# A change to a kernel

A Trainium2 kernel in raw Bass. Each change is traced through the code before it is run; then its result is given, and at the end why.

## The inputs

From the reference program:

~~~python
kernel_name = 'mk_cond_seq_d2_seqx_r4_787b85'
~~~

The reference program's inputs, by name, type and shape:

~~~text
x: float32 [2, 1024, 288]
cond_1152: float32 [2, 288]
L0_cond_W_qkv: float32 [288, 864]
L0_cond_b_qkv: float32 [864]
L0_cond_W_proj: float32 [288, 288]
L0_cond_b_proj: float32 [288]
L0_cond_W_fc1: float32 [288, 1152]
L0_cond_b_fc1: float32 [1152]
L0_cond_W_fc2: float32 [1152, 288]
L0_cond_b_fc2: float32 [288]
L0_cond_W_ada: float32 [288, 1728]
L0_cond_b_ada: float32 [1728]
L1_cond_w_adaln: float32 [288, 1728]
L1_cond_b_adaln: float32 [1728]
L1_cond_w_qkv: float32 [288, 864]
L1_cond_b_qkv: float32 [864]
L1_cond_w_proj: float32 [288, 288]
L1_cond_b_proj: float32 [288]
L1_cond_w_gate: float32 [288, 4]
L1_cond_w1: float32 [4, 288, 1152]
L1_cond_b1: float32 [4, 1152]
L1_cond_w2: float32 [4, 1152, 288]
L1_cond_b2: float32 [4, 288]
~~~

## The kernel

This version passes the check below. Parts that the changes do not touch are left out, as marked.

~~~python
from contextlib import ExitStack
import concourse.bass as bass
from concourse import mybir
ACT = mybir.ActivationFunctionType
ALU = mybir.AluOpType
AX_X = mybir.AxisListType.X
F32 = mybir.dt.float32
F32R = mybir.dt.float32r
BF16 = mybir.dt.bfloat16
ds = bass.ds
P = 128
B, SEQ, C, H = 2, 1024, 288, 16
D = C // H
FF = 4 * C
E = 4
TOKENS = B * SEQ
TILES = TOKENS // P
FULL = C // P
REST = C - FULL * P
KC = FULL + 1
NF = FF // P
BLK = 512
TPB = BLK // P
# ... lines 24 to 29 stand in the diff
GROUPS = B * GPB
KT = SEQ // P
PARTS = ((0, 0), (1, 0), (0, 1))
I32 = mybir.dt.int32
# ... lines 34 to 37 left out
TOP_K = 2
EBLOCKS = TOP_K * TOKENS // EBLK + E - 1
DEAD_BLOCKS = EBLOCKS - TOP_K * TOKENS // EBLK
# ... lines 41 to 45 left out
W_LO = slice(REST, 2 * REST)
H_LO = slice(2 * REST, STACK)
# ... lines 48 to 52 left out
Q_TERMS, K_TERMS = (0, 0, 1), (0, 1, 0)
ROWS = len(Q_TERMS) * D
LANES = P // 2
PAIRS = HG // 2
# ... lines 57 to 74 left out
def row(ap, n):
    return ap.rearrange("(o c) -> o c", o=1).broadcast_to([n, ap.shape[0]])
def scopes(nc, ctx, stage, extra=()):
    def sb(name, shape, dt):
        return ctx.enter_context(nc.sbuf_tensor(f"{stage}_{name}", shape, dt))
    def banks(name, n, width=1):
        shape = [P, 512] if width == 1 else [P, width, 512]
        return [ctx.enter_context(nc.psum_tensor(f"{stage}_{name}{i}", shape, F32)) for i in range(n)]
    sems = list(extra)
    @ctx.callback
    def _():
        nc.clear_and_free_semaphores(sems)
        nc.all_engine_barrier()
    def sem(name):
# ... lines 89 to 94 stand in the diff
AW = 6 * C // NA
MOD_PARTS = (0, 1, 3, 4)
def ada_rows(nc, ps, sc, w, j, n):
    r = CK + 1 if j == 0 else CK
    return nc.tensor.matmul(ps[32 * n:32 * n + B, 0:AW], sc[0:r, j, :], w[0:r, j, n * AW:(n + 1) * AW],
                            start=(j == 0), stop=(j == NK - 1), tile_position=(0, 32 * n))
def ada_columns(nc, T, psT, arow, n):
    for j, (c0, r) in enumerate(CHUNK):
        at = slice((j * 4 + n) * B, (j * 4 + n + 1) * B)
        a0 = MOD_PARTS[n] * C + c0
        if j < FULL:
            last = nc.tensor.transpose(psT[0:P, at], arow[:, a0:a0 + P], T.ident[0:B, 0:B])
            continue
        for m in range(len(PARTS)):
            last = nc.tensor.matmul(psT[m * REST:(m + 1) * REST, at], arow[:, a0:a0 + REST], T.ident[0:B, 0:B],
                                    start=True, stop=True, tile_position=(0, m * REST))
    return last
def ada_modulation(nc, T, l, psT):
    for j, (_, r) in enumerate(CHUNK):
        last = nc.vector.tensor_tensor(T.mod[l][0:r, :, j], psT[0:r, j * 4 * B:(j + 1) * 4 * B].rearrange(
            "p (n b) -> p n b", n=4), T.plus[0:r], ALU.add)
# ... lines 116 to 119 left out
class FirstNorm:
# ... lines 121 to 136 left out
    def variance(self, nc, dve):
# ... lines 138 to 142 left out
        nc.vector.tensor_scalar(self.veps[:], self.mv[:, :, 1], EPS, None, ALU.add).then_inc(self.var_ready, 1)
# ... lines 144 to 157 left out
def modulation(nc, T, x, cond, W):
    with ExitStack() as ctx:
        sb, banks, sem = scopes(nc, ctx, "ada")
# ... lines 161 to 164 left out
        arow = sb("ada_rows0", [B, 6 * C], F32)
# ... lines 166 to 182 left out
        rows_ready = sem("rows_ready")
        rows_out = sem("rows_out")
# ... lines 185 to 190 left out
        def _(sp):
# ... lines 192 to 198 left out
            sp.dma_start(T.X[:, TPB:TILES, 0:C], tiles[:, TPB:TILES, :]).then_inc(T.x_rest_in, 16)
            sp.wait_ge(w_qkv_in, 16 * CHUNK_LOADS)
        @block.gpsimd
        def _(pool):
            nc.gpsimd.memset(T.ident[:], 0.0).then_inc(ident0, 1)
# ... lines 204 to 218 left out
            nc.gpsimd.tensor_copy(T.sel_parts[:], both[:]).then_inc(sel_ready, 1)
            pool.wait_ge(sel_ready, 4)
        @block.scalar
        def _(act):
# ... lines 223 to 225 left out
            act.wait_ge(rows_ready, 1)
            for n in range(NA // 2, NA):
                nc.scalar.activation(arow[:, n * AW:(n + 1) * AW], ps[32 * n:32 * n + B, 0:AW], ACT.Copy
                                     ).then_inc(rows_out, 1)
            F.root(nc, act)
            F.apply(nc, act, T.X)
            for n, (part, b) in enumerate(gates):
                act.wait_ge(gate_ready, n + 1)
                nc.scalar.activation(T.gate[0][:, part // 3, b, :], psG[n][:, 0:C], ACT.Copy).then_inc(gate_out, 1)
        @block.vector
        def _(dve):
# ... lines 237 to 248 left out
            dve.wait_ge(rows_ready, 1)
            for n in range(NA // 2):
                nc.vector.tensor_copy(arow[:, n * AW:(n + 1) * AW], ps[32 * n:32 * n + B, 0:AW]).then_inc(rows_out, 1)
# ... lines 252 to 256 left out
        def _(pe):
# ... lines 258 to 263 left out
            last.then_inc(rows_ready, 1)
            pe.wait_ge(rows_out, NA)
# ... lines 266 to 272 left out
def wait_alone(eng, sem, value, passed):
    eng.wait_ge(sem, value)
    eng.sem_inc(passed, 1)
class Steps:
    def __init__(self, sem):
        self.sem, self.n = sem, 0
# ... lines 279 to 302 left out
def norm_variance(nc, dve, N, X, i):
    for t in range(TPB):
        last = nc.vector.bn_stats(N.stats[:, t, :], X[:, ds(i * TPB + t, 1), 0:C].rearrange("p o c -> p (o c)"))
# ... lines 306 to 308 left out
        last = nc.vector.bn_aggr(N.mv[:, t, :], N.stats[:, t, :])
    last.then_inc(N.steps, 1)
    dve.wait_ge(N.steps, i * 3 + 2)
    nc.vector.tensor_scalar(N.veps[:], N.mv[:, :, 1], EPS, None, ALU.add).then_inc(N.var_ready, 1)
# ... lines 313 to 323 left out
        last = nc.scalar.activation(N.xn[:, t, :], x, ACT.Identity, scale=N.rstd[:, t:t + 1], bias=N.shift[:, t:t + 1])
    last.then_inc(N.xn_ready, 1)
def norm_transposes(nc, pe, N, T, psT, i, xn=None):
# ... lines 327 to 342 left out
def norm_modulate(nc, act, N, mod, which, psT, b, hT, i):
    def high(j):
        act.wait_ge(N.h_ready, (i + 1) * KC + j + 1)
        nc.scalar.activation(hT(*part_places(j)[0]), N.h[0:CHUNK[j][1], j, :], ACT.Copy).then_inc(N.hi_ready, 1)
    for j, (_, r) in enumerate(CHUNK):
# ... lines 348 to 358 left out
        (hi, _), (lo, rows) = part_places(j)
# ... lines 360 to 364 left out
def split_high(nc, w, f32, whi):
    for j, (_, r) in enumerate(CHUNK):
        hi = HI + j if j < FULL else STK
        nc.scalar.activation(w[0:r, hi, :], f32[0:r, j, :], ACT.Copy).then_inc(whi, 1)
# ... lines 369 to 392 left out
        self.nc, self.T, self.pieces, self.raw, self.wparts = nc, T, pieces, raw, wparts
# ... lines 394 to 413 left out
        nc, T, raw, n = self.nc, self.T, self.raw, self.next
# ... lines 415 to 424 left out
        at, lo = (W_LO, 0) if strips else (slice(0, P), 1)
# ... lines 426 to 447 left out
def qkv_stage(nc, T, l, W, pieces, later=None):
    with ExitStack() as ctx:
        sb, banks, sem = scopes(nc, ctx, f"qkv{l}")
# ... lines 451 to 461 left out
        psV = banks("v", 2)
# ... lines 463 to 497 left out
        def _(pool):
# ... lines 499 to 505 left out
            nc.gpsimd.memset(T.KS0[:].bitcast(F32), 1.0).then_inc(v_filled, 1)
# ... lines 507 to 517 left out
        def _(act):
            act.sem_inc(N.h_ready, KC)
            for c in range(QK_CHUNKS):
                act.sem_inc(stored[c], 16 * stores[c])
            act.sem_inc(N.std_ready, 1)
# ... lines 523 to 540 left out
        def _(dve):
            dve.sem_inc(v_out, 2)
            dve.sem_inc(N.parts_ready, KC)
            dve.sem_inc(N.steps, 3)
            dve.sem_inc(N.var_ready, 1)
            dve.sem_inc(N.shift_ready, 1)
# ... lines 547 to 551 left out
            def body(i, more):
                if more:
                    norm_variance(nc, dve, N, T.X, i + 1)
                for c in range(QK_CHUNKS):
                    r = chunk_rows(c)
                    dve.wait_ge(high_ready, i * QK_CHUNKS + c + 1)
                    nc.vector.scalar_tensor_tensor(out=parts[c][0:r, 1, :], in0=psQ[c % QK_BANKS][0:r, :],
                                                   scalar=bqk[0:r, c:c + 1], in1=parts[c][0:r, 0, :].bitcast(F32),
                                                   op0=ALU.add, op1=ALU.subtract
# ... lines 561 to 564 left out
                for t in range(TPB):
# ... lines 566 to 568 left out
                    nc.vector.tensor_tensor(dst, psV[t % 2][:, 0:C].rearrange("p (g j d) -> p g j d", g=GPB, j=HG),
                                            bv[:].rearrange("p (g j d) -> p g j d", g=GPB, j=HG),
                                            ALU.add).then_inc(v_out, 1)
                    if more and t == 2:
                        norm_low(nc, dve, N, hT_of(i + 1), i + 1)
            over_blocks(dve, body)
        @block.tensor
# ... lines 576 to 582 stand in the diff
                for c in range(QK_CHUNKS):
                    r = chunk_rows(c)
                    c0 = c * CHUNK_HEADS * D
                    if c >= QK_BANKS:
                        pe.wait_ge(low_ready, i * QK_CHUNKS + c - QK_BANKS + 1)
                    for n, (ws, hs, rows) in enumerate(PASSES):
                        if c == 0 and n % len(PARTS) == 0:
                            pe.wait_ge(N.parts_ready, (i + 1) * KC + n // len(PARTS) + 1)
                        last = nc.tensor.matmul(psQ[c % QK_BANKS][0:r, :], w[0:rows, ws, c0:c0 + r], hT[0:rows, hs, at:at + BLK],
# ... lines 592 to 595 left out
                for t in range(TPB):
                    pe.wait_ge(v_out, i * TPB + t + 1)
                    for n, (ws, hs, rows) in enumerate(PASSES):
                        last = nc.tensor.matmul(psV[t % 2][:, 0:C], hT[0:rows, hs, at + t * P:at + (t + 1) * P],
# ... lines 600 to 605 left out
UNITS = HG * TPB
PER_STEP = UNITS // KT
AHEAD = 6
TURN_LEAD, COPY_LAG, RECIP_LAG, SPREAD_LAG = 3, 1, 4, 7
def unit_at(q):
    span, n = divmod(q, UNITS)
    i, p, t = 1 - n % 2, n // 2 // TPB, n // 2 % TPB
    return span // HALVES, span % HALVES, i, p, t
def units_of(st):
    first = UNITS + AHEAD + PER_STEP * st
# ... lines 616 to 620 left out
    span, rest = divmod(st + TURN_LEAD, KT)
    return span if rest == 0 and 0 < span < SPANS else None
def span_behind(st, lag):
    span, rest = divmod(st - lag, KT)
    return span - 1 if rest == 0 and span > 0 else None
def ring_counts():
    n, maxima, turned, divided = 0, {}, {}, {}
    for q in range(UNITS + AHEAD):
        n += 1
        if q == UNITS - 1:
            maxima[0] = n
        if q == UNITS + 1:
            n += 1
            turned[0] = n
    for st in range(STEPS):
        for q in units_of(st):
            n += 1
            if q % UNITS == UNITS - 1:
                maxima[q // UNITS] = n
# ... lines 640 to 647 left out
def attention_stage(nc, T, l, W, pieces):
    with ExitStack() as ctx:
        early = l == 0
        sb, banks, sem = scopes(nc, ctx, f"att{l}", T.stored + ([T.x_rest_in, T.ada_in] if early else []))
        QS = [T.QS0] + [sb(f"QS{s}", [P, HALVES, PAIRS, BLK], F32R) for s in range(1, SLOTS)]
        KS = [T.KS0] + [sb(f"KS{s}", [P, PAIRS, SEQ], F32R) for s in range(1, SLOTS)]
        PR = [sb(f"probs{s}", [P, HG, BLK], F32) for s in range(2)]
        negm = [sb(f"neg_max{half}", [P, UNITS], F32) for half in range(HALVES)]
        mrow = sb("neg_max_rows", [UNITS, 2, P], F32R)
        OZ = [sb(f"OZ{s}", [P, BLK], F32) for s in range(HALVES)]
        sums = [sb(f"sums{s}", [P, HG * BLK // P], F32) for s in range(HALVES)]
# ... lines 659 to 665 stand in the diff
        else:
            wgate = sb("w_gate_rows", [P, C, E], F32)
            G = sb("router_rows", [P, B, C, E], F32)
            prod = sb("router_products", [P, C, E], F32)
        psS = banks("scores", 3)
        psM = banks("for_max", 2, 2)
        psO = banks("out", 1)[0]
# ... lines 673 to 678 left out
        ring_ready = sem("ring_ready")
        ring_read = sem("ring_read")
# ... lines 681 to 687 left out
        last_inverse = sem("last_inverted")
# ... lines 689 to 692 left out
        rows_ready = sem("rows_ready")
        rows_out = sem("rows_out")
        cols_ready = sem("cols_ready")
        cols_out = sem("cols_out")
# ... lines 697 to 702 stand in the diff
        ROWS_AT, COLUMNS_AT, MOD_AT = (1, 3, 5), 8, 13
        maxima, turned, divided = ring_counts()
        def score_bank(st, n):
            if st < TAIL or n < 3:
                return psS[(HG * min(st, TAIL) + n) % 3][:]
            return psM[st % 2][:, 1, :]
        block = ctx.enter_context(nc.Block())
        @block.sync
        def _(sp):
            def store_max(span):
                g, half = divmod(span, HALVES)
                sp.wait_ge(ring_read, turned[span])
                for i in range(2):
                    for e in range(2):
                        at = i * LANES + ROWS + e
                        sp.dma_start(QS[g % SLOTS][at:at + 1, half, :, :].bitcast(F32),
                                     mrow[i * UNITS // 2:(i + 1) * UNITS // 2, e, :].bitcast(F32)
                                     ).then_inc(m_loaded[half], 16)
            def turn_sums(span):
                g, half = divmod(span, HALVES)
                rows = slice(D, P, 32)
# ... lines 724 to 728 left out
                for e in range(2):
                    sp.dma_start(RR[half][slice(D + e, P, 32), :].bitcast(F32), inv[half][:, e, :].bitcast(F32)
                                 ).then_inc(inv_in[half], 16)
            if early:
                sp.wait_ge(rows_out, NA)
                sp.dma_start(T.ada_scr, arow[:, 0:6 * C]).then_inc(row_stored, 16)
                sp.wait_ge(row_stored, 16)
                for dst, part in spread_rows:
                    src = T.ada_scr[:, part * C:(part + 1) * C].rearrange("(o b) c -> o b c", o=1)
                    sp.dma_start(dst, src.broadcast_to([P, B, C])).then_inc(wide_in, 16)
# ... lines 739 to 753 left out
        def _(pool):
# ... lines 755 to 819 left out
            for g in range(1, GROUPS):
# ... lines 821 to 825 left out
                if g == SLOTS - 1:
                    if early:
                        pool.wait_ge(wide_in, 16 * len(spread_rows))
                        nc.gpsimd.tensor_scalar(T.mrow[:, 1], T.mrow[:, 1], 1.0, None, ALU.add).then_inc(plus_added, 1)
                    pool.wait_ge(wp_in, 16 * (H + 1))
                    for b in reversed(range(B)):
                        nc.gpsimd.tensor_tensor(T.wp[:, b, :, 0:C], T.wp[:, 0, :, 0:C],
                                                T.gate[l][:, 0, b:b + 1, :].broadcast_to([P, GPB, C]), ALU.mult
# ... lines 834 to 837 left out
            if early:
# ... lines 839 to 841 left out
        @block.scalar
        def _(act):
            def finish(span):
                act.wait_ge(pv_done, (span + 1) * KT)
                if span >= HALVES:
                    act.wait_ge(ring_read, divided[span - HALVES])
                nc.scalar.activation(OZ[span % HALVES][:], psO[:], ACT.Copy).then_inc(oz_ready, 1)
            if early:
                act.wait_ge(rows_ready, 1)
                for n in range(NA):
                    nc.scalar.activation(arow[:, n * AW:(n + 1) * AW], psA[32 * n:32 * n + B, 0:AW], ACT.Copy
# ... lines 853 to 858 stand in the diff
                for n, j in enumerate(head_order(st)):
                    act.wait_ge(scores_ready, HG * st + n + 1)
                    nc.scalar.activation(PR[st % 2][:, j, :], score_bank(st, n), ACT.Exp, scale=SCALE
                                         ).then_inc(exp_done, 1)
# ... lines 863 to 866 left out
        def _(dve):
            ring = 0
            def reduce(q):
                nonlocal ring
                g, half, i, p, t = unit_at(q)
                c = i * UNITS // 2 + p * TPB + t
                dve.wait_ge(ring_ready, ring + 1)
                nc.vector.tensor_reduce(negm[half][:, c:c + 1], psM[ring % 2][:].rearrange("p a n -> p (a n)"),
                                        AX_X, ALU.max, negate=True).then_inc(ring_read, 1)
# ... lines 876 to 882 stand in the diff
                nc.vector.tensor_copy(mrow[:, 0, :], turn).then_inc(mhi_ready, 1)
                dve.wait_ge(mhi_ready, span + 1)
                last = nc.vector.tensor_tensor(mrow[:, 1, :], turn, mrow[:, 0, :].bitcast(F32), ALU.subtract)
                last.then_inc(ring_read, 1)
                ring += 1
# ... lines 888 to 896 left out
            def divide(span):
                nonlocal ring
                g, half = divmod(span, HALVES)
                dve.wait_ge(ring_ready, ring + 1)
                nc.vector.tensor_tensor(T.O[:, g, half * BLK:(half + 1) * BLK], OZ[half][:], psM[ring % 2][:, 0, :],
                                        ALU.mult).then_inc(ring_read, 1)
                ring += 1
            def last_divide(span):
                g, half = divmod(span, HALVES)
                dve.wait_ge(ring_ready, ring + 1)
                nc.vector.reciprocal(last[:], psM[ring % 2][:, 0, :]).then_inc(last_inverse, 1)
# ... lines 908 to 915 stand in the diff
                    dve.wait_ge(cols_ready, 1)
                    ada_modulation(nc, T, 1, psC).then_inc(cols_out, 1)
            for st in range(STEPS):
                for q in units_of(st):
                    reduce(q)
# ... lines 921 to 928 left out
        def _(pe):
            ring = 0
            def ring_free():
                if ring >= 2:
                    pe.wait_ge(ring_read, ring - 1)
            def max_half(q, keys):
                nonlocal ring
                g, half, i, p, t = unit_at(q)
                s = g % SLOTS
                if keys == 0:
                    if q % (HALVES * UNITS) == 0 and g:
                        pe.wait_ge(loaded[s], ((g - (0 if s else SLOTS)) // SLOTS + 1) * LOADS)
                    ring_free()
                rows = slice(i * LANES, i * LANES + ROWS)
                last = nc.tensor.matmul(psM[ring % 2][:, keys, :], QS[s][rows, half, p, t * P:(t + 1) * P],
                                        KS[s][rows, p, keys * BLK:(keys + 1) * BLK], start=True, stop=True)
                if keys == 1:
                    last.then_inc(ring_ready, 1)
# ... lines 947 to 955 stand in the diff
                nonlocal ring
                g, half = divmod(span, HALVES)
                pe.wait_ge(inv_in[half], 32 * g + 32)
                ring_free()
                nc.tensor.matmul(psM[ring % 2][:, 0, :], T.sel_parts[:], RR[half][:], start=True, stop=True
                                 ).then_inc(ring_ready, 1)
                ring += 1
            def score(st, n):
# ... lines 964 to 973 left out
                elif st == TAIL:
                    pe.wait_ge(ring_read, maxima[SPANS - 1])
                elif st >= TAIL + 2:
                    pe.wait_ge(exp_done, HG * (st - 1))
                rows = slice(i * LANES, i * LANES + ROWS + 2)
# ... lines 979 to 981 left out
            def weigh(st, n0, n1):
# ... lines 983 to 988 left out
                for j in range(HG):
                    last = nc.tensor.matmul(psO[32 * j:32 * j + 32, n0:n1], T.V[:, g, k, 32 * j:32 * j + 32],
                                            PR[st % 2][:, j, n0:n1], start=(k == 0 and n0 == 0),
# ... lines 992 to 1000 stand in the diff
                if q in ROWS_AT:
                    for n in range(NA):
                        last = ada_rows(nc, psA, T.sc, T.w_ada, ROWS_AT.index(q), n)
                    if q == ROWS_AT[-1]:
                        last.then_inc(rows_ready, 1)
                if COLUMNS_AT <= q < COLUMNS_AT + 4:
                    if q == COLUMNS_AT:
                        pe.wait_ge(rows_out, NA)
                    last = ada_columns(nc, T, psC, arow, q - COLUMNS_AT)
# ... lines 1010 to 1022 stand in the diff
                cut = BLK // 2 if units and plain and st and (st - 1) % KT else 0
                score(st, 0)
                if units:
                    max_half(units[0], 0)
                score(st, 1)
                if units:
                    max_half(units[0], 1)
# ... lines 1030 to 1032 left out
                if units:
                    max_half(units[1], 0)
                score(st, 3)
                if units:
                    max_half(units[1], 1)
                if st:
                    weigh(st - 1, cut, BLK)
                if (span := span_turned(st)) is not None:
                    turn(span)
                if (span := span_behind(st, SPREAD_LAG)) is not None:
                    spread(span)
            weigh(STEPS - 1, 0, BLK)
            pe.wait_ge(oz_ready, SPANS)
# ... lines 1046 to 1057 stand in the diff
        raw = [sb(f"w_f32{n}", [P, FF], F32) for n in range(2)]
        raw_in = [sem(f"raw_in{n}") for n in range(2)]
        hi_split = sem("hi_split")
        piece_split = sem("piece_split")
# ... lines 1062 to 1109 left out
        def _(act):
            act.sem_inc(N.h_ready, KC)
# ... lines 1112 to 1122 left out
        def _(dve):
            dve.sem_inc(N.parts_ready, KC)
            def update(i):
                for t in range(TPB):
                    dve.wait_ge(proj_ready, i * TPB + t + 1)
                    x = T.X[:, ds(i * TPB + t, 1), 0:C].rearrange("p o c -> p (o c)")
                    nc.vector.tensor_tensor(x, psP[t][:, 0:C], x, ALU.add).then_inc(added, 1)
# ... lines 1130 to 1133 left out
            def body(i, before, more):
                if more:
                    update(i + 1)
                norm_low(nc, dve, N, lambda slot, rows: T.hT[rows, slot, ds(i * BLK, BLK)], i)
            over_inner_blocks(dve, body)
        @block.tensor
        def _(pe):
            pe.sem_inc(N.xt_ready, KC)
            def project(i):
                b, half = divmod(i, HALVES)
                for t in range(TPB):
                    if i:
                        pe.wait_ge(added, (i - 1) * TPB + t + 1)
                    at = half * BLK + t * P
                    for g in range(GPB):
                        last = nc.tensor.matmul(psP[t][:, 0:C], T.O[:, b * GPB + g, at:at + P], T.wp[:, b, g, 0:C],
                                                start=(g == 0), stop=(g == GPB - 1))
                    last.then_inc(proj_ready, 1)
            project(0)
# ... lines 1153 to 1159 stand in the diff
        RING = 3
        LAG = 2
        w1, w2, b1, b2 = T.w1, T.w2, T.b1, T.b2
        taken = 0
        def in_O(name, shape, dt):
            nonlocal taken
# ... lines 1166 to 1169 left out
        g32 = [in_O(f"gelu{n}", [P, BLK], F32) for n in range(RING)]
        upd = in_O("update", [P, TPB, C], F32)
        gb2 = in_O("gated_b2", [P, B, C], F32)
        hp = [sb(f"hidden_parts{n}", [P, 2, BLK], F32R) for n in range(RING)]
# ... lines 1174 to 1176 left out
        psH = banks("hidden", RING)
        psY = banks("y", YB)
# ... lines 1179 to 1193 left out
        def _(sp):
            load_w_qkv(sp, T, following, next_in)
            sp.wait_ge(blank_ready, 1)
            for t in range(ETILES):
                sp.dma_start(T.slots.rearrange("(k t p) r -> t p k r", t=ETILES, p=P)[t],
                             blank[:, t:t + 1, :].broadcast_to([P, SLOT_ROWS // EBLK, ROW])).then_inc(blank_out, 16)
# ... lines 1200 to 1216 left out
        def _(act):
            for k in range(NBLK * NF):
                act.wait_ge(h_ready, k + 1)
                if k >= RING:
                    act.wait_ge(parts_ready, k - RING + 1)
# ... lines 1222 to 1226 left out
        def _(dve):
# ... lines 1228 to 1237 left out
            def add(i):
# ... lines 1239 to 1241 left out
                nc.vector.tensor_tensor(x, x, upd[:], ALU.add).then_inc(updated, 1)
            for k in range(NBLK * NF):
                i, f = divmod(k, NF)
                dve.wait_ge(gelu_ready, k + 1)
                if k >= RING:
                    dve.wait_ge(used, k - RING + 1)
                nc.vector.tensor_copy(hp[k % RING][:, 0, :], g32[k % RING][:]).then_inc(hi_ready, 1)
# ... lines 1249 to 1269 left out
            add(NBLK - 1)
        @block.tensor
        def _(pe):
            def up(k):
                i, f = divmod(k, NF)
                if k >= RING:
                    pe.wait_ge(gelu_ready, k - RING + 1)
                for n, (ws, hs, rows) in enumerate(PASSES):
                    last = nc.tensor.matmul(psH[k % RING][:], w1[0:rows, ws, f * P:(f + 1) * P],
                                            T.hT[0:rows, hs, i * BLK:(i + 1) * BLK],
                                            start=(n == 0), stop=(n == len(PASSES) - 1))
                last.then_inc(h_ready, 1)
            def down(k):
                i, f = divmod(k, NF)
                pe.wait_ge(parts_ready, k + 1)
                for t in range(TPB):
# ... lines 1286 to 1288 left out
                    for n, (wpart, hpart) in enumerate(PARTS):
                        last = nc.tensor.matmul(psY[m % YB][:, 0:C], hp[k % RING][:, hpart, t * P:(t + 1) * P],
                                                w2[:, wpart, f, :], start=(f == 0 and n == 0),
                                                stop=(f == NF - 1 and n == 2))
                last.then_inc(used, 1)
            for k in range(NBLK * NF):
                up(k)
                if k >= LAG:
# ... lines 1297 to 1302 stand in the diff
    w1 = [own(scope, f"w1_parts{n}_", [P, SLOT, FF], F32R) for n in range(2)]
    w1_at = nc.sbuf_base - SLOT * FF * 4
    with ExitStack() as ctx:
        sb, banks, sem = scopes(nc, ctx, f"experts{l}")
        NG = len(ROUTED)
        RING, LAG, XG = 3, 2, 4
        GT = max(n for _, n in ROUTED)
        def placed(at, end):
            def take(name, shape, dt):
                nonlocal at
# ... lines 1313 to 1328 left out
        HR = rt("slot_rows", [P, TILES, ROW], F32)
# ... lines 1330 to 1339 left out
        first = rt("first_slots", [P, E], F32)
# ... lines 1341 to 1369 left out
        hp = [ot(f"hidden_parts{n}", [P, 2, EBLK], F32R) for n in range(RING)]
# ... lines 1371 to 1373 left out
        g32 = [wt(f"gelu{n}", [P, EBLK], F32) for n in range(RING)]
        yb = wt("y_biased", [P, ETILES, C], F32)
        gfull = wt("gate_rows", [P, ETILES, C], F32)
        psP = banks("proj", TPB)
        psT = banks("turned", 2)
        psL = banks("logits", 1)[0]
        psC = banks("counts", 1)[0]
        psH, psY = psP[0:RING], [psP[RING], psL, psC]
# ... lines 1382 to 1391 left out
        centered = sem("centered")
        scaled = sem("scaled")
        ex_ready = sem("ex_ready")
        pos_ready = sem("pos_ready")
        route_steps = sem("route_steps")
        filled = sem("rows_filled")
        row_out = sem("row_out")
        w2_in = sem("w2_in")
        xg_in = [sem(f"xg_in{n}") for n in range(XG)]
        xg_turned = sem("xg_turned")
        xhi_ready = sem("xhi_ready")
        xparts_ready = sem("xparts_ready")
        up_ready = sem("up_ready")
        gelu_ready = sem("gelu_ready")
# ... lines 1406 to 1417 left out
        def _(dve):
            def add(j):
                dve.wait_ge(proj_ready, j + 1)
                x = T.X[:, j, :]
                nc.vector.tensor_tensor(x, psP[j % TPB][:, 0:CE], x, ALU.add).then_inc(added, 1)
            def statistics(i):
                j0, n = ROUTED[i]
                dve.wait_ge(added, j0 + n)
                if i:
                    dve.wait_ge(norm_steps, 3 * i)
                    dve.wait_ge(scaled, j0)
# ... lines 1429 to 1437 left out
                nc.vector.tensor_scalar(veps[:, 0:n], mv[:, 0:n, 1], EPS, None, ALU.add).then_inc(var_ready, 1)
# ... lines 1439 to 1442 left out
            def rows(i):
                j0, n = ROUTED[i]
                b = j0 * P // SEQ
                dve.wait_ge(norm_steps, 3 * i + 3)
                for t in range(n):
# ... lines 1448 to 1454 left out
                    nc.vector.scalar_tensor_tensor(out=h, in0=h, scalar=rstd[:, t:t + 1], in1=T.mrow[:, 0, b, :],
                                                   op0=ALU.mult, op1=ALU.add).then_inc(scaled, 1)
            def over_experts(ap, n):
                return ap.rearrange("p (t o) -> p t o", o=1).broadcast_to([P, n, E])
            def choose(i):
                n = ROUTED[i][1]
                j0, b = ROUTED[i][0], ROUTED[i][0] * P // SEQ
# ... lines 1462 to 1502 left out
            def weights(i):
                j0, n = ROUTED[i]
# ... lines 1505 to 1514 left out
            def place(i):
                j0, n = ROUTED[i]
# ... lines 1517 to 1561 left out
                seen["rows"] = route(nc.vector.scalar_tensor_tensor(out=row_of[:], in0=eb[:], scalar=float(SLOTS_PER_E),
                                                                    in1=off[:], op0=ALU.mult, op1=ALU.add))
# ... lines 1564 to 1586 left out
            def split(b, f):
                k = b * NF + f
                dve.wait_ge(gelu_ready, k + 1)
                if k >= RING:
                    dve.wait_ge(used, k - RING + 1)
                nc.vector.tensor_copy(hp[k % RING][:, 0, :], g32[k % RING][:]).then_inc(hi_ready, 1)
# ... lines 1593 to 1636 left out
        def _(sp):
# ... lines 1638 to 1647 left out
            for i, (j0, n) in enumerate(ROUTED):
                sp.wait_ge(added, j0 + n)
# ... lines 1650 to 1659 left out
            sp.wait_ge(row_out, 16 * TOP_K * TILES)
# ... lines 1661 to 1674 left out
            sp.dma_start(out.rearrange("b (q r) c -> (b q) (r c)", r=TILES),
                         T.acc[0:TOKENS].rearrange("(q r) c -> q (r c)", r=TILES)).then_inc(stored, 16)
            sp.wait_ge(stored, 16)
        @block.gpsimd
        def _(pool):
# ... lines 1680 to 1695 left out
            consts(nc.gpsimd.tensor_scalar(first[:], nums[:, 0:E], float(SLOTS_PER_E), None, ALU.mult))
# ... lines 1697 to 1699 left out
            nc.gpsimd.iota(HR[:, :, ID_AT].bitcast(I32), [[P, TILES]], base=0, channel_multiplier=1).then_inc(filled, 1)
            for b in range(B):
                half = slice(b * TILES // B, (b + 1) * TILES // B)
                nc.gpsimd.memset(HR[:, half, FLAG_AT], float(b)).then_inc(filled, 1)
            pool.wait_ge(filled, 1 + B)
            for i, (j0, n) in enumerate(ROUTED):
                pool.wait_ge(route_steps, seen["weights", i])
                for t in range(n):
                    pool.wait_ge(scaled, j0 + t + 1)
                    for r in range(TOP_K):
                        nc.gpsimd.indirect_dma_start(
                            T.slots[:, :], bass.IndirectOffsetOnAxis(slots[:, j0 + t, r:r + 1], 0),
                            HR[:, j0 + t, :], None).then_inc(row_out, 16)
            def add_out(b):
                if b == 0:
                    pool.wait_ge(acc_in, 16 * NG)
                for t in range(ETILES):
                    n = b * ETILES + t
                    pool.wait_ge(y_ready, n + 1)
                    if b:
                        pool.wait_ge(added_out, 16 * ETILES * b)
                    nc.gpsimd.indirect_dma_start(
                        T.acc[:, :], bass.IndirectOffsetOnAxis(xg[b % XG][:, t, ID_AT:ID_AT + 1].bitcast(U32), 0),
                        y[b % 2][:, t, :], None, compute_op=ALU.add).then_inc(added_out, 16)
# ... lines 1724 to 1726 left out
        def _(act):
# ... lines 1728 to 1736 left out
            def high(b):
                for j in range(KC):
# ... lines 1739 to 1744 left out
                    nc.scalar.activation(xT[b % 2][rows, hi, :], src, ACT.Copy).then_inc(xhi_ready, 1)
# ... lines 1746 to 1749 left out
            for b in range(EBLOCKS):
                if b:
                    e = act.value_load(e_of[0:1, b:b + 1], min_val=0, max_val=E - 1)
                for f in range(NF):
                    k = b * NF + f
                    act.wait_ge(up_ready, k + 1)
                    if k >= RING:
                        act.wait_ge(parts_ready, k - RING + 1)
# ... lines 1758 to 1762 left out
        def _(pe):
# ... lines 1764 to 1795 left out
            def turn_rows(b):
                pe.wait_ge(xg_in[b % XG], 16 * (b // XG + 1))
                if b:
                    pe.wait_ge(xparts_ready, KC * b)
                x = xg[b % XG]
                for k in range(FULL):
                    for t in range(ETILES):
                        last = nc.tensor.transpose(psT[0][:, k * EBLK + t * P:k * EBLK + (t + 1) * P],
                                                   x[:, t, k * P:(k + 1) * P], T.ident[:])
                last.then_inc(xg_turned, 1)
                for t in range(ETILES):
                    for n in range(len(PARTS)):
                        last = nc.tensor.matmul(psT[1][n * REST:(n + 1) * REST, t * P:(t + 1) * P],
                                                x[:, t, FULL * P:C], T.ident[:], start=True, stop=True,
                                                tile_position=(0, n * REST))
                last.then_inc(xg_turned, 1)
            def up(b, f):
# ... lines 1813 to 1816 left out
                if k >= RING:
                    pe.wait_ge(gelu_ready, k - RING + 1)
                for n, (ws, hs, rows) in enumerate(PASSES):
                    last = nc.tensor.matmul(psH[k % RING][:, 0:EBLK], w1[b % 2][0:rows, ws, f * P:(f + 1) * P],
# ... lines 1821 to 1823 left out
            def down(k):
# ... lines 1825 to 1831 left out
                for t in range(ETILES):
                    n = b * ETILES + t
                    if f == 0 and n >= RING:
                        pe.wait_ge(yb_ready, n - RING + 1)
                    for i, (wpart, hpart) in enumerate(PARTS):
                        last = nc.tensor.matmul(psY[n % RING][:, 0:C], hp[k % RING][:, hpart, t * P:(t + 1) * P],
# ... lines 1838 to 1847 stand in the diff
                    k = b * NF + f
                    if k >= LAG:
                        down(k - LAG)
                    if b + 1 < EBLOCKS and f == 5:
                        turn_rows(b + 1)
# ... lines 1853 to 1867 left out
def program(nc, A, out):
# ... lines 1869 to 1871 left out
    with ExitStack() as ctx:
        sb = lambda name, shape, dt: ctx.enter_context(nc.sbuf_tensor(name, shape, dt))
        T = Shared()
        T.X = sb("X", [P, TILES, CE], F32)
        T.route = sb("router_constants", [P, 2, B, E], F32)
        T.ident = sb("ident", [P, P], F32)
        T.mod = [sb(f"mod{l}", [P, 4, KC, B], F32) for l in range(2)]
        T.gate = [sb(f"gate{l}", [P, 2, B, C], F32) for l in range(2)]
        T.mrow = sb("mlp_norm_rows1", [P, 2, B, C], F32)
        T.sel = sb("sel", [P, P], F32)
        T.sel_parts = sb("sel_parts", [P, P], F32R)
        T.sc = sb("silu_cond", [CK + 1, NK, B], F32)
        T.pick = sb("pick_entry", [B, B, P], F32)
        T.plus = sb("plus_one", [P, 4, B], F32)
        T.x_rest_in = nc.alloc_semaphore(name="x_rest_in")
        T.ada_in = nc.alloc_semaphore(name="w_ada1_in")
        T.qk_scr = nc.dram_tensor("qk_halves", (GROUPS, 2, 2, HG * D, SEQ), F32).ap()
        T.slots = nc.dram_tensor("slot_rows", (SLOT_ROWS, ROW), F32).ap()
        T.ada_scr = nc.dram_tensor("ada_rows", (B, 6 * C), F32).ap()
        T.acc = nc.dram_tensor("sums_of_experts", (TOKENS + EBLK, C), F32).ap()
        T.w1_scr = nc.dram_tensor("w1_parts", (E, P, SLOT, FF), F32).ap()
        T.w2_scr = nc.dram_tensor("w2_parts", (E, P, 2, NF, C), F32).ap()
        T.O = sb("heads_out", [P, GROUPS, SEQ], F32)
        T.O_at = nc.sbuf_base - GROUPS * SEQ * 4
        T.w_qkv = T.O[:].rearrange("p g n -> p (g n)")[:, GROUPS * SEQ - KC * 3 * C:].rearrange("p (k n) -> p k n", k=KC)
        flat = T.O[:].rearrange("p g n -> p (g n)")
        T.w_ada = flat[0:CK + 1, GROUPS * SEQ - NK * 6 * C:].rearrange("p (k n) -> p k n", k=NK)
        T.xn0 = [flat[:, at:at + TPB * C].rearrange("p (t c) -> p t c", t=TPB) for at in (0, 3 * BLK + 6 * C)]
        T.wp = sb("w_proj", [P, B, GPB, CE], F32)
        T.wp_at = nc.sbuf_base - B * GPB * CE * 4
        splits = [(layers[1], e, e, kind, k) for e in range(E) for kind in (1, 2) for k in range(KC)]
        modulation(nc, T, A["x"], A["cond_1152"], layers[0])
        for l, W in enumerate(layers):
            own = lambda scope, name, shape, dt: scope.enter_context(nc.sbuf_tensor(f"{name}{l}", shape, dt))
            with ExitStack() as scope:
                T.stored = [nc.alloc_semaphore(name=f"stored{l}_{c}") for c in range(QK_CHUNKS)]
# ... lines 1908 to 1942 left out
~~~

## The check

Each version is built for the chip and then run in the instruction-level simulator with its race detector on. The run must end, and the outputs must be finite and agree with the reference within bounds. A version can fail by a data race, a semaphore race, a deadlock, NaN or inf, wrong values, a read of memory that it has not written, or a refusal by the build. The simulator fills memory that was never written with NaN and refuses most reads of bytes that still belong to an earlier tile.

## Change 1, to the kernel above

~~~diff
--- before.py
+++ after.py
@@ -24,6 +24,7 @@
 NBLK = TOKENS // BLK
 HALVES = SEQ // BLK
 EPS = 1e-6
+LARGEST = 3.0e38
 SCALE = float(D) ** -0.5
 HG = 4
 GPB = H // HG
@@ -89,6 +90,10 @@
         sems.append(nc.alloc_semaphore(name=f"{stage}_{name}"))
         return sems[-1]
     return sb, banks, sem
+def keep_busy(nc, T, bank, n):
+    many = T.sel_parts[:].rearrange("p (o n) -> p o n", o=1).broadcast_to([P, 4, P])
+    for _ in range(n):
+        nc.tensor.matmul(bank.rearrange("p (o n) -> p o n", o=4), T.sel_parts[:], many, start=True, stop=True)
 CK = C // 3
 NK = C // CK
 NA = P // 32
@@ -576,7 +581,9 @@
         def _(pe):
             pe.sem_inc(N.xt_ready, KC)
             pe.sem_inc(N.xn_ready, 1)
+            keep_busy(nc, T, psV[0][:], 4)
             norm_transposes(nc, pe, N, T, psT, 0, T.xn0[l])
+            keep_busy(nc, T, psV[0][:], 3)
             pe.wait_ge(w_ready, KC)
             for i in range(NBLK):
                 at = i % 2 * BLK
@@ -659,7 +666,7 @@
         full = sb("inverse", [P, HG * BLK // P], F32)
         inv = [sb(f"inverse_parts{s}", [P, 2, HG * BLK // P], F32R) for s in range(HALVES)]
         RR = [sb(f"inverse_rows{s}", [P, BLK], F32R) for s in range(HALVES)]
-        last = sb("last_inverse", [P, BLK], F32)
+        last = PR[0][:, 0, :]
         if pieces:
             S = Splitter(nc, T, pieces, sb("w_f32", [P, FF], F32), [sb(f"w_parts{n}", [P, 2, FF], F32R) for n in range(2)],
                          sem)
@@ -697,6 +704,19 @@
         row_stored = sem("row_stored")
         wide_in = sem("wide_in")
         plus_added = sem("plus_added")
+        diff_ready = sem("diff_ready")
+        gain_ready = sem("gain_ready")
+        minus_ready = sem("minus_ready")
+        minus = sb("minus_keys", [P, PAIRS, BLK], F32R)
+        gains = [PR[1][:, n, :] for n in range(2)]
+        PLAIN, HEAD_SLOTS = 2, 3
+        HEAD_ITEMS = UNITS + AHEAD + 1
+        def head_item(q):
+            return q + (q > UNITS + 1)
+        def head_banks(n):
+            if n % HEAD_SLOTS < 2:
+                return psM[n % HEAD_SLOTS][:, 0, :], psM[n % HEAD_SLOTS][:, 1, :]
+            return psS[2][:], psO[:]
         arow = PR[0][0:B].rearrange("p j n -> p (j n)")
         psA, psC = psS[0], psS[1]
         spread_rows = [(T.gate[1][:, 0], 2), (T.gate[1][:, 1], 5), (T.mrow[:, 0], 3), (T.mrow[:, 1], 4)]
@@ -853,6 +873,14 @@
                                          ).then_inc(rows_out, 1)
                 act.wait_ge(row_stored, 16)
                 act.wait_ge(cols_ready, 1)
+            nc.scalar.activation(minus[:], T.KS0[:, :, 0:BLK].bitcast(F32), ACT.Copy, scale=-1.0).then_inc(minus_ready, 1)
+            for q in range(PLAIN, UNITS + AHEAD):
+                n = head_item(q)
+                act.wait_ge(diff_ready, q - PLAIN + 1)
+                if q >= PLAIN + 2:
+                    act.wait_ge(ring_read, head_item(q - 2) + 1)
+                nc.scalar.activation(gains[q % 2], head_banks(n)[1], ACT.Relu).then_inc(gain_ready, 1)
+            act.wait_ge(ring_read, HEAD_ITEMS)
             for st in range(STEPS):
                 if st >= 2:
                     act.wait_ge(pv_done, st - 1)
@@ -876,7 +904,7 @@
                 ring += 1
             def max_rows(span):
                 nonlocal ring
-                turn = psM[ring % 2][0:UNITS, 0, 0:P]
+                turn = (psM[ring % 2][:, 0, :] if span else head_banks(ring)[0])[0:UNITS, 0:P]
                 dve.wait_ge(ring_ready, ring + 1)
                 if span:
                     dve.wait_ge(m_loaded[(span - 1) % HALVES], 64 * ((span - 1) // HALVES + 1))
@@ -908,8 +936,22 @@
                 dve.wait_ge(last_inverse, 1)
                 nc.vector.tensor_tensor(T.O[:, g, half * BLK:(half + 1) * BLK], OZ[half][:], last[:], ALU.mult
                                         ).then_inc(ring_read, 1)
+            def head_max(q):
+                nonlocal ring
+                g, half, i, p, t = unit_at(q)
+                c = i * UNITS // 2 + p * TPB + t
+                here = head_banks(ring)[0]
+                dve.wait_ge(ring_ready, ring + 1)
+                dve.wait_ge(gain_ready, q - PLAIN + 1)
+                nc.vector.tensor_tensor_reduce(out=here, in0=here, in1=gains[q % 2], scale=-1.0, scalar=LARGEST,
+                                               op0=ALU.add, op1=ALU.min, accum_out=negm[half][:, c:c + 1]
+                                               ).then_inc(ring_read, 1)
+                ring += 1
             for q in range(UNITS + AHEAD):
-                reduce(q)
+                if q < PLAIN:
+                    reduce(q)
+                else:
+                    head_max(q)
                 if q == UNITS + 1:
                     max_rows(0)
                 if early and q == MOD_AT:
@@ -947,9 +989,13 @@
                     ring += 1
             def turn(span):
                 nonlocal ring
-                ring_free()
+                if span:
+                    ring_free()
+                else:
+                    head_free()
                 pe.wait_ge(ring_read, maxima[span])
-                nc.tensor.transpose(psM[ring % 2][0:UNITS, 0, 0:P], negm[span % HALVES][:], T.ident[:]
+                at = (psM[ring % 2][:, 0, :] if span else head_banks(ring)[0])[0:UNITS, 0:P]
+                nc.tensor.transpose(at, negm[span % HALVES][:], T.ident[:]
                                     ).then_inc(ring_ready, 1)
                 ring += 1
             def spread(span):
@@ -992,9 +1038,26 @@
                                             stop=(k == KT - 1 and n1 == BLK), tile_position=(0, 32 * j))
                 if n1 == BLK:
                     last.then_inc(pv_done, 1)
-            def unit(q):
-                max_half(q, 0)
-                max_half(q, 1)
+            def head_free():
+                if ring >= HEAD_SLOTS:
+                    pe.wait_ge(ring_read, ring - HEAD_SLOTS + 1)
+            def head_unit(q):
+                nonlocal ring
+                g, half, i, p, t = unit_at(q)
+                rows = slice(i * LANES, i * LANES + ROWS)
+                queries = T.QS0[rows, half, p, t * P:(t + 1) * P]
+                first, second = (T.KS0[rows, p, keys * BLK:(keys + 1) * BLK] for keys in range(2))
+                head_free()
+                if q == PLAIN:
+                    pe.wait_ge(minus_ready, 1)
+                here, other = head_banks(ring)
+                if q >= PLAIN:
+                    nc.tensor.matmul(other, queries, second, start=True, stop=False)
+                    nc.tensor.matmul(other, queries, minus[rows, p, :], start=False, stop=True).then_inc(diff_ready, 1)
+                else:
+                    nc.tensor.matmul(other, queries, second, start=True, stop=True)
+                nc.tensor.matmul(here, queries, first, start=True, stop=True).then_inc(ring_ready, 1)
+                ring += 1
             def ada(q):
                 if q == ROWS_AT[0]:
                     pe.wait_ge(T.ada_in, 32)
@@ -1010,13 +1073,14 @@
                     if q == COLUMNS_AT + 3:
                         last.then_inc(cols_ready, 1)
             for q in range(UNITS + AHEAD):
-                unit(q)
+                head_unit(q)
                 if early:
                     ada(q)
                 if q == UNITS + 1:
                     turn(0)
             if early:
                 pe.wait_ge(cols_out, 1)
+            pe.wait_ge(ring_read, HEAD_ITEMS)
             for st in range(STEPS):
                 units = list(units_of(st))
                 plain = span_turned(st) is None and span_behind(st, SPREAD_LAG) is None
@@ -1046,12 +1110,14 @@
             ring_free()
             nc.tensor.matmul(psM[ring % 2][:, 0, :], T.sel[:], OZ[HALVES - 1][:], start=True, stop=True
                              ).then_inc(ring_ready, 1)
+            keep_busy(nc, T, psO[:], 12)
 def project_stage(nc, T, l, W):
     with ExitStack() as ctx:
         sb, banks, sem = scopes(nc, ctx, f"proj{l}")
         N = Norm(sb, sem)
         psT = banks("xT", KC)
         psP = banks("proj", TPB)
+        psF = banks("idle", 1)[0]
         proj_ready = sem("proj_ready")
         added = sem("added")
         weights_in = sem("weights_in")
@@ -1153,7 +1219,10 @@
             for i in range(NBLK):
                 if i + 1 < NBLK:
                     project(i + 1)
+                else:
+                    keep_busy(nc, T, psF[:], 24)
                 norm_transposes(nc, pe, N, T, psT, i)
+            keep_busy(nc, T, psF[:], 6)
 def mlp_stage(nc, T, l, W, pieces, following):
     with ExitStack() as ctx:
         sb, banks, sem = scopes(nc, ctx, f"mlp{l}")
@@ -1297,6 +1366,7 @@
                     down(k - LAG)
             for k in range(NBLK * NF - LAG, NBLK * NF):
                 down(k)
+            keep_busy(nc, T, psH[0][:], 10)
 ROUTED = [(0, 3), (3, 5), (8, 5), (13, 3)]
 def experts_stage(nc, T, own, scope, l, W, out):
     w2all = own(scope, "w2_parts", [P, E, 2, NF, C], F32R)
@@ -1838,10 +1908,12 @@
                                                 w2all[:, ds(experts[b], 1), wpart, f, :].rearrange("p o c -> p (o c)"),
                                                 start=(f == 0 and i == 0), stop=(f == NF - 1 and i == len(PARTS) - 1))
                 last.then_inc(used, 1)
-            turn_rows(0)
             pe.wait_ge(added, TILES)
             pe.wait_ge(route_steps, seen["counts_read"])
             pe.wait_ge(route_steps, seen["experts"])
+            pe.wait_ge(row_out, 16 * (TOP_K * TILES - 3))
+            keep_busy(nc, T, psP[RING][:], 16)
+            turn_rows(0)
             for b in range(EBLOCKS):
                 for f in range(NF):
                     up(b, f)
~~~

### Trace

1. The diff, hunk by hunk.
 - `LARGEST = 3.0e38` is a new constant.
 - `keep_busy` issues `n` matmuls of `T.sel_parts` into one bank.
 - qkv: 4 and 3 such matmuls go into `psV[0]`.
 - attention: `last` becomes `PR[0][:, 0, :]`.
 - attention: new semaphores `diff_ready`, `gain_ready`, `minus_ready`; new tile `minus` [P, PAIRS, BLK] F32R; `gains` in `PR[1]`; helpers `head_item` and `head_banks`, the latter over psM, psS[2] and psO.
 - ScalarE: writes `minus`, then a Relu loop for q = 2..21, then a wait on `ring_read`.
 - `max_rows` takes its bank from `head_banks` for span 0.
 - VectorE: `head_max` replaces `reduce` for q >= 2.
 - TensorE: `turn` uses `head_free` and `head_banks` for span 0.
 - TensorE: `unit` becomes `head_unit`; there is a wait for HEAD_ITEMS before the steps.
 - Fillers: psO at the end of attention, a new bank psF in project, psH[0] in mlp.
 - experts: a wait on `row_out`, a filler into `psP[RING]`, and `turn_rows(0)` moved down.

2. `keep_busy` in qkv. Does the filler disturb the V sums? The fillers stand before the block loop on TensorE, and the first V group writes `psV[0]` later on that queue. The Trainium skill's TensorE page says that matmuls start and complete in program order. VectorE reads psV only after the real group. `T.sel_parts` is written in modulation, under `sel_ready`. The operand broadcast to [P, 4, P] fills 512 columns, which is one bank. Closed.

3. Banks and space. Attention has 3 + 4 + 1 = 8 banks. Project has KC 3 + TPB 4 + psF 1 = 8. In SBUF, `minus` is 2 * 512 * 4 = 4096 bytes and the removed `last` was 2048, so growth is 2 KiB; the full sum cannot be formed from the printed lines.

4. `last` over `PR[0]`. Could a weigh still read it? The final TensorE part waits `oz_ready` for SPANS, and each OZ copy follows `pv_done` for its whole span. `last_divide` waits `ring_ready` of a matmul after that. Closed.

5. Ring numbers. UNITS = 4 * 4 = 16, so q runs 0..21. Items 0..17 are q 0..17, item 18 is the turn, and items 19..22 are q 18..21: 23 = HEAD_ITEMS. `maxima[0]` is 16. `turn(0)` at ring 18 waits `ring_read` >= 16 twice. `head_banks(18)` is psM[0] on both TensorE and VectorE. For q = 0 and 1, `reduce` reads psM[0] and psM[1], which are `head_banks(0)` and `head_banks(1)`. After the head, ring is 23 on both engines. Counts agree.

6. `head_max`. Is it legal and right? One tensor input is in PSUM and the other, `gains`, in SBUF, so the rule of one PSUM input per VectorE instruction holds. The value is -(S1 + relu(S2 - S1)) = -max, reduced with min from 3e38. Reuse of `gains[q % 2]` waits `ring_read` >= `head_item(q - 2) + 1`, the read two units back. Sound.

7. Who supplies `minus` on time? TensorE at the third unit runs `if q == PLAIN:` `pe.wait_ge(minus_ready, 1)`, with PLAIN = 2. The only increment is on ScalarE: `nc.scalar.activation(minus[:], ... scale=-1.0).then_inc(minus_ready, 1)`. Its place on ScalarE matters. For layer 0, `early = l == 0` is true, and ScalarE's printed body begins with `if early:` `act.wait_ge(rows_ready, 1)`, copies NA rows with `rows_out`, then runs `act.wait_ge(row_stored, 16)` and `act.wait_ge(cols_ready, 1)`. The `minus` line stands after these, outside the `if`.

8. Who supplies `rows_ready`? Question: does TensorE raise it before q = 2? Its loop is `head_unit(q)`, then `if early: ada(q)`. In `ada`, `if q == ROWS_AT[-1]: last.then_inc(rows_ready, 1)` with `ROWS_AT = (1, 3, 5)`, so the increment comes in `ada(5)`. `cols_ready` rises at `COLUMNS_AT + 3` = 11.
 - q = 0: head_unit, no ada rows.
 - q = 1: head_unit, then `ada_rows` chunk 0, no increment.
 - q = 2: head_unit calls `head_free` (ring 2, no wait), then waits `minus_ready` >= 1, which is still 0.
 ScalarE is at `rows_ready` >= 1, which is still 0. Each wait needs an instruction behind the other engine's wait.

9. Can anything break the cycle? The semaphores are created for this stage by `sem(...)`. ScalarE's body is printed from `def finish` through the early block except the lines inside the diff, and those show nothing ahead of the early waits that raises `minus_ready`. The wait in `head_unit` does not depend on `early`. VectorE does `reduce(0)` and `reduce(1)`, then waits for ring item 2, which never comes. The sync queue waits `rows_out` >= NA, also behind `rows_ready`. Before the change the units had no need of ScalarE in the head, so `ada(5)` was reached. The cycle is closed on every schedule at layer 0.

10. Project, mlp and attention fillers. psF has no reader. psH[0] was last read before `parts_ready` 36, which `down(35)` awaits. psO is finished by `oz_ready`. No fault there.

11. experts. `pe.wait_ge(row_out, 16 * (TOP_K * TILES - 3))` is 16 * 29 = 464 of 512. The pool loop issues 32 indirect DMAs onto `row_out` with no wait on it between them. The skill's DMA page says that an intermediate count does not tell which DMAs landed when several share one semaphore. Different increments can therefore meet this wait, a possible semaphore race, though right behind it stand a filler and `turn_rows(0)`, itself guarded by `xg_in`. It lies in the last layer's stage, far after layer 0's attention.

12. Weighing. Two places stand out: the cycle of steps 7 to 9, certain and in the first attention stage, and the `row_out` wait, which is reached only if the run gets to the experts. The expected result is that TensorE stops at `minus_ready` and ScalarE at `rows_ready` in layer 0, a deadlock.

Verdict before the run: it deadlocks (chance of passing: 2 in 100).

### Result

The version deadlocked.

~~~text
DeadlockException: Deadlock detected!
simulate(): machine quiescent with 44 timeline(s) still parked — deadlock:
  core 0 I-1318: parked on SemWait { wait: SyncWait { sync_type: semaphore, id: 139, ant_name: Some("att0_rows_out"), wait_mode: sem_ge_imm, wait_value: Some(4), wait_reg: None }, receive_overhead_ns: 0 }
  core 0 I-1533: parked on SemWait { wait: SyncWait { sync_type: semaphore, id: 116, ant_name: Some("att0_m_loaded0"), wait_mode: sem_ge_imm, wait_value: Some(64), wait_reg: None }, receive_overhead_ns: 8 }
  core 0 I-1767: parked on SemWait { wait: SyncWait { sync_type: semaphore, id: 138, ant_name: Some("att0_rows_ready"), wait_mode: sem_ge_imm, wait_value: Some(1), wait_reg: None }, receive_overhead_ns: 8 }
  core 0 I-3036: parked on SemWait { wait: SyncWait { sync_type: semaphore, id: 121, ant_name: Some("att0_ring_ready"), wait_mode: sem_ge_imm, wait_value: Some(3), wait_reg: None }, receive_overhead_ns: 11 }
  core 0 I-3782: parked on SemWait { wait: SyncWait { sync_type: semaphore, id: 147, ant_name: Some("att0_minus_ready"), wait_mode: sem_ge_imm, wait_value: Some(1), wait_reg: None }, receive_overhead_ns: 29 }
[cut]
~~~

## Trying a fix

Steps 7 to 9 found it: att0_minus_ready 1 is TensorE, att0_rows_ready 1 ScalarE, att0_ring_ready 3 VectorE, att0_rows_out 4 sync. Both minus and the Relus through q = 5 must precede the rows_ready wait. Step 11's partial row_out count is completed too.

~~~diff
--- before.py
+++ after.py
@@ -867,11 +867,4 @@
                     act.wait_ge(ring_read, divided[span - HALVES])
                 nc.scalar.activation(OZ[span % HALVES][:], psO[:], ACT.Copy).then_inc(oz_ready, 1)
-            if early:
-                act.wait_ge(rows_ready, 1)
-                for n in range(NA):
-                    nc.scalar.activation(arow[:, n * AW:(n + 1) * AW], psA[32 * n:32 * n + B, 0:AW], ACT.Copy
-                                         ).then_inc(rows_out, 1)
-                act.wait_ge(row_stored, 16)
-                act.wait_ge(cols_ready, 1)
             nc.scalar.activation(minus[:], T.KS0[:, :, 0:BLK].bitcast(F32), ACT.Copy, scale=-1.0).then_inc(minus_ready, 1)
             for q in range(PLAIN, UNITS + AHEAD):
@@ -881,4 +874,12 @@
                     act.wait_ge(ring_read, head_item(q - 2) + 1)
                 nc.scalar.activation(gains[q % 2], head_banks(n)[1], ACT.Relu).then_inc(gain_ready, 1)
+                if early and q == ROWS_AT[-1]:
+                    act.wait_ge(rows_ready, 1)
+                    for a in range(NA):
+                        nc.scalar.activation(arow[:, a * AW:(a + 1) * AW], psA[32 * a:32 * a + B, 0:AW], ACT.Copy
+                                             ).then_inc(rows_out, 1)
+            if early:
+                act.wait_ge(row_stored, 16)
+                act.wait_ge(cols_ready, 1)
             act.wait_ge(ring_read, HEAD_ITEMS)
             for st in range(STEPS):
@@ -1912,5 +1913,5 @@
             pe.wait_ge(route_steps, seen["counts_read"])
             pe.wait_ge(route_steps, seen["experts"])
-            pe.wait_ge(row_out, 16 * (TOP_K * TILES - 3))
+            pe.wait_ge(row_out, 16 * TOP_K * TILES)
             keep_busy(nc, T, psP[RING][:], 16)
             turn_rows(0)
~~~

Moving minus alone would stop head_unit(5), whose ring_read 3 needs the q = 2 Relu. Now Relu 5 needs only head_unit(5), ada(5) then frees the copies, and ada(8) gets rows_out. The arow and gains tiles stay disjoint, and both early waits still precede Exp. Remaining risks are the SBUF total, the semantics of the fused reduction and hidden lines in the experts stage; the full row_out count removes the partial wait. Chance of passing: 77 in 100.

The patched version passed the check.

The pass, in the simulator and not on a chip, confirms that the moved waits cure the deadlock. "the Relus through q = 5 must precede" is false: `head_unit(5)` needs only `ring_read` >= 3, so the Relu of q = 2. "Relu 5 needs only head_unit(5)" omits `ring_read` >= 4. No run tested the `row_out` hunk alone; waiting for 512 adds order and gives up the filler's overlap with the last DMAs.

## Why change 1 failed

The deciding rule comes from the code: each engine's stream is in order, and two waits, each standing ahead of the increment that the other needs, form a cycle. In the passing kernel the early block stood there too, but `unit` needed nothing from ScalarE, so `ada(5)` was reached. A chip would hang as well; the Trainium skill's hang page names unsatisfiable semaphore waits as a cause.

The trace in hindsight. The forecast of the deadlock was right, and steps 7 to 9 decided it; the ring item awaited is item 2 counted from 0, as step 9 said. Step 3's space sum was left unformed, and step 10 rested partly on left-out mlp lines; the pass of the patched version, which keeps the fillers and the new tile, agrees in the simulator. The second suspicion, step 11's wait for 464 of 512 on `row_out`, was not reached in the failing run, and the patched version waits for all 512. Whether the checker would have refused the old wait was not run.

To carry over. When a change makes one engine wait early for a new product of another, check every wait that stands ahead of that product on the producing engine, and whether any of them is raised only after the new wait.
